# A change to a kernel

A Trainium2 kernel in Tile. Each change is traced through the code before it is run; then its result is given, and at the end why.

## The inputs

The reference program's inputs, by name, type and shape:

~~~text
x: float32 [8, 100, 512]
ctx_1024: float32 [8, 722, 512]
L0_attn_Wi: float32 [512, 512]
L0_attn_bi: float32 [512]
L0_attn_Wg: float32 [512, 512]
L0_attn_bg: float32 [512]
L0_attn_Wo: float32 [512, 512]
L0_attn_bo: float32 [512]
L0_xattn_gamma_media: float32 [512]
L0_xattn_beta_media: float32 [512]
L0_xattn_gamma_lat: float32 [512]
L0_xattn_beta_lat: float32 [512]
L0_xattn_Wq: float32 [512, 1024]
L0_xattn_bq: float32 [1024]
L0_xattn_Wkv: float32 [512, 2048]
L0_xattn_bkv: float32 [2048]
L0_xattn_Wo: float32 [1024, 512]
L0_xattn_bo: float32 [512]
L0_ffn_Wr: float32 [512, 8]
L0_ffn_br: float32 [8]
L0_ffn_W1: float32 [8, 512, 2048]
L0_ffn_W2: float32 [8, 2048, 512]
~~~

## The kernel

This version passes the check below. Parts that the changes do not touch are left out, as marked.

~~~python
from contextlib import ExitStack, nullcontext
import concourse.bass as bass
import concourse.tile as tile
from concourse import mybir
from concourse.masks import make_identity
from concourse._compat import with_exitstack
F32 = mybir.dt.float32
FR = mybir.dt.float32r
F16 = mybir.dt.float16
I32 = mybir.dt.int32
U32 = mybir.dt.uint32
AF = mybir.ActivationFunctionType
# ... lines 13 to 16 left out
P = 128
B, TQ, D = 8, 100, 512
NT = B * TQ
KD = D // P
M = 722
S = M + TQ
# ... lines 23 to 25 left out
NE, FF = 8, 2048
EPS = 1e-5
# ... lines 28 to 30 left out
HALF = 384, 416
NTT = 7
GROUPS = (0, (128, 128)), (256, (128, 128)), (512, (128, 128, 32))
MANUAL = {mybir.EngineType.PE, mybir.EngineType.DVE, mybir.EngineType.Activation}
class Rows:
    def __init__(me, kern, u, j):
        me.kern, me.nc = kern, kern.nc
        me.u, me.j, me.n = u, j, GROUPS[u % 3][1][j]
        me.c = slice(j * P, j * P + me.n)
    def products(me):
# ... lines 41 to 53 left out
        me.s = sp.rearrange("p a c -> p (a c)")[:, :S]
        me.a = me.kern.ap.tile([P, 950], F32, tag="a", name=f"a{u}_{j}")
# ... lines 56 to 62 left out
        me.s = me.a[:, :S]
    def max(me):
        n = me.n
        me.mx = me.kern.small.tile([P, 1], F32, tag="mx", name="mx")[:n]
        me.sm = me.kern.small.tile([P, 1], F32, tag="sm", name="sm")[:n]
        me.nc.vector.tensor_reduce(me.mx, me.s[:n], AX.X, ALU.max)
        me.nc.vector.tensor_scalar(me.mx, me.mx, -SCALE, None, ALU.mult)
    def exp(me):
        me.nc.scalar.activation(me.a[:me.n, :S], me.s[:me.n], AF.Exp, bias=me.mx, scale=SCALE, accum_out=me.sm)
# ... lines 72 to 76 left out
    def turn(me):
        n = me.n
        me.t = {}
        for k0, k1 in ((0, 4), (4, 7)) if n == P else ((0, 7),):
            t = me.kern.tr(f"at{me.u}_{me.j}_{k0}")
            if n < P:
                t = t.rearrange("p k n -> p (k n)")[:, :NKT * n].rearrange("p (k n) -> p k n", n=n)
            for k in range(k0, k1):
                me.nc.tensor.transpose(t[:, k - k0, :n], me.a[:n, k * P:(k + 1) * P], me.kern.ident[:n, :n])
            me.t[k0] = t[:, :k1 - k0, :n]
    def high(me, k0, k1):
        me.nc.scalar.copy(me.at[0][:, k0:k1, me.c], me.t[k0])
    def low(me, k0, k1):
        me.nc.vector.tensor_tensor(me.at[1][:, k0:k1, me.c], me.t[k0], me.at[0][:, k0:k1, me.c].bitcast(F32), ALU.subtract)
# ... lines 91 to 96 stand in the diff
        nc = tc.nc
        self.const = ctx.enter_context(tc.tile_pool(name="const", bufs=1))
        self.dram = ctx.enter_context(tc.tile_pool(name="scratch", bufs=1, space=DRAM))
        self.ps = ctx.enter_context(tc.tile_pool(name="ps", bufs=2, space=PSUM))
        self.small = ctx.enter_context(tc.tile_pool(name="small", bufs=4))
        self.ident = self.const.tile([P, P], F32, name="ident")
        make_identity(nc, self.ident)
        self.nw = 0
        self.mhalf = self.const.tile([P, 8], F32, name="mhalf")
        nc.gpsimd.memset(self.mhalf, -0.5)
    def pools(self, st):
        return lambda n, bufs, side="left": st.enter_context(
            self.tc.tile_pool(name=n, bufs=bufs, side=side, reuse_waits="tile"))
    def big(self, name):
        return self.ps.tile([P, 2, 512], F32, tag="big", name=name)
    def acc(self, name):
        return self.ps.tile([P, 512], F32, tag="acc", name=name)
    def tr(self, name):
        return self.ps.tile([P, 4, P], F32, tag="tr", name=name)
    def split(self, hi, lo, src):
        self.nc.scalar.copy(hi, src)
        self.nc.vector.tensor_tensor(lo, src, hi.bitcast(F32), ALU.subtract)
    def mm3(self, out, pairs, late=False):
# ... lines 120 to 126 stand in the diff
            self.nc.tensor.matmul(out, a, b, start=(q == 0), stop=(q == 3 * n - 1))
    def rows_bcast(self, pool, src, n, parts, name):
        t = pool.tile([parts, n], F32, name=name)
        self.nc.sync.dma_start(t, src.rearrange("(o n) -> o n", o=1).to_broadcast([parts, n]))
        return t
    def rstd(self, out, var, n, parts):
        self.nc.vector.tensor_scalar(out, var, EPS, None, ALU.add)
        self.nc.gpsimd.tensor_tensor(out, out, self.mhalf[:parts, :n], ALU.pow)
    def stats(self, mv, src, parts):
# ... lines 136 to 163 stand in the diff
        return raw
    def weight_pair(self, splits, i, name):
        return [splits[i % len(splits)].tile([P, 4, 512], FR, tag=t, name=f"{name}_{t[1:]}") for t in ("whi", "wlo")]
    def phase_ab(self, cst):
        nc, tc, io = self.nc, self.tc, self.io
        self.x1d = self.dram.tile([B, TQ, D], F32, name="x1d")
        self.lnd = self.dram.tile([2, B, TQ, D], F32, name="lnd")
        self.lntd = self.dram.tile([2, B, P, KD, TQ], F32, name="lntd")
        self.qpd = [self.dram.tile([P, KD, 4, ROWS], F32, name=f"qpd{i}") for i in range(2)]
        with ExitStack() as st:
            pool = self.pools(st)
            one, t2, wp = pool("ab1", 1), pool("abt", 3), pool("abw", 3)
            a2s, ast = st.enter_context(ExitStack()), st.enter_context(ExitStack())
            a2 = self.pools(a2s)("a2", 2, "right")
            wa = self.pools(ast)("wa", 1, "right")
            def col(src, n, name):
# ... lines 180 to 222 stand in the diff
            gl = self.rows_bcast(one, io["gl"], D, TQ, "gl")
# ... lines 224 to 295 stand in the diff
                        pt = [self.acc(f"qp{hp}{dt}{hf}{j}") for j in range(2)]
                    else:
                        pt = self.big(f"qp{hp}{dt}{hf}")
                        pt = [pt[:, j, :] for j in range(2)]
                    stg = sp.tile([P, 4, 2, TQ], F32, tag="s", name=f"stg{hp}{dt}{hf}")
                    for j in range(2):
                        h = (2 * hp + j) % 4
                        self.mm3(pt[j][:, :400], [((w[0][:, h, d], w[1][:, h, d]), (q[0][:, j, c], q[1][:, j, c]))])
                    for j in range(2):
# ... lines 305 to 339 stand in the diff
            q_heads(0, 1)
# ... lines 341 to 346 stand in the diff
            self.prep(0, 1)
            q_keys(2, 0)
            self.prep(0, 2)
            q_keys(3, 0)
            self.prep(0, 3)
            q_heads(2, 1)
            self.prep(0, 4)
            q_heads(3, 1)
            self.prep(0, 5)
            raw = one.tile([P, KD, NT], F32, tag="T1", name="qraw0")
            self.load_queries(0, raw)
            self.load_queries(1)
            q_keys(1, 1)
            self.split_queries(0, one.tile([P, KD, NT], FR, tag="T0", name="q_0"), raw)
            self.first_rows = [Rows(self, 0, j) for j in range(2)]
            for r in self.first_rows:
                r.products()
# ... lines 364 to 366 left out
            q_keys(2, 1)
            q_keys(3, 1)
    def media(self, cst):
# ... lines 370 to 372 left out
        self.gm = self.rows_bcast(gb, self.io["gm"], D, P, "gm")
        self.bm = self.rows_bcast(gb, self.io["bm"], D, P, "bm")
        self.raws, self.xts, self.qs, self.qraws = {}, {}, {}, {}
    def load_rows(self, b):
        for kt in range(6):
            n = min(P, M - kt * P)
            self.raws[b, kt] = self.rawp.tile([P, D], F32, tag="raw", name=f"raw{b}_{kt}")
            self.nc.sync.dma_start(self.raws[b, kt][:n], self.io["ctx"][b, kt * P:kt * P + n, :])
    def load_latents(self, b):
        self.xts[b] = [(self.xtb if b % 2 else self.xta).tile([P, KD, S], FR, tag=f"xt{i}", name=f"xt{i}_{b}") for i in range(2)]
        for i in range(2):
            self.nc.sync.dma_start(self.xts[b][i][:, :, M:].bitcast(F32), self.lntd[i, b])
    def load(self, b):
        self.load_latents(b)
        self.load_rows(b)
    def load_queries(self, u, raw=None):
        r0, rows = GROUPS[u % 3]
        n = sum(rows)
        if raw is None:
            raw = self.qraws[u] = (self.qrp if u % 2 else self.qp).tile([P, KD, 288], F32, tag="qraw", bufs=1, name=f"qraw{u}")
        self.nc.sync.dma_start(raw[:, :, :n], self.qpd[u // 12][:, :, u // 3 % 4, r0:r0 + n])
    def split_queries(self, u, t, raw):
        n = sum(GROUPS[u % 3][1])
        self.nc.scalar.copy(t[:, :, :n], raw[:, :, :n])
        self.nc.vector.tensor_tensor(t[:, :, 320:576], raw[:, :, :256], t[:, :, :256].bitcast(F32), ALU.subtract)
# ... lines 398 to 414 stand in the diff
        with ExitStack() as st:
            pool = self.pools(st)
            self.xtb, self.qp, two, xnp, otp, one = pool("cxtb", 1), pool("cq", 2), pool("c2", 2), pool("cxn", 9), pool("cot", 2), pool("c1", 1)
            self.init_slots(one)
            raws, xts, xns = self.raws, self.xts, {}
            def keys(b, kt):
                if kt == 6:
                    n = S - 6 * P
                    t = xnp.tile([P, D], FR, tag="x6", bufs=2, name=f"x6_{b}")
                    nc.gpsimd.memset(t[32:64].bitcast(F32), 0.0)
                    for i in range(2):
                        nc.sync.dma_start(t[64 * i:64 * i + n].bitcast(F32), self.lnd[i, b, 6 * P - M:])
                    xns[b, kt] = t
                    return
                t = [xnp.tile([P, D], FR, tag=f"xn{i}", name=f"xn{i}_{b}_{kt}") for i in range(2)]
                xns[b, kt] = t
                n = min(P, M - kt * P)
                nc.scalar.copy(t[0][:n], raws[b, kt][:n])
                if kt == 5:
                    for i in range(2):
                        nc.sync.dma_start(t[i][n:].bitcast(F32), self.lnd[i, b, :P - n])
            def keys_low(b, kt):
                if kt < 6:
                    n = min(P, M - kt * P)
# ... lines 439 to 444 left out
            class Values:
                def __init__(me, u, at):
                    me.u, me.at, me.b, me.n = u, at, u // 3, sum(GROUPS[u % 3][1])
                    me.ot = otp.tile([P, KD, 288], F32, tag="ot", name=f"ot{u}")
                    me.o = {}
                def products(me, dt):
                    at, n = me.at, me.n
                    d = slice(dt * P, (dt + 1) * P)
                    o = me.o[dt] = self.acc(f"o{me.u}_{dt}")[:, :n]
                    for kt in range(6):
                        x = xns[me.b, kt]
                        nc.tensor.matmul(o, x[1][:, d], at[0][:, kt, :n], start=(kt == 0), stop=False)
                        nc.tensor.matmul(o, x[0][:, d], at[1][:, kt, :n], start=False, stop=False)
                        nc.tensor.matmul(o, x[0][:, d], at[0][:, kt, :n], start=False, stop=False)
                    x = xns[me.b, 6]
                    nc.tensor.matmul(o, x[:118, d], at[0][:118, 6, :n], start=False, stop=False)
                    nc.tensor.matmul(o, x[:54, d], at[1][:54, 6, :n], start=False, stop=True)
                def copy(me, dt):
                    (nc.scalar.copy if dt % 2 else nc.vector.tensor_copy)(me.ot[:, dt, :me.n], me.o[dt])
                    if dt == KD - 1 and me.u < 3 * B - 1:
                        me.store()
                def store(me):
                    r0, t0 = GROUPS[me.u % 3][0], me.b * TQ
                    cut = min(max(HALF[0] - t0, 0), TQ)
                    for half, a, z in ((0, 0, cut), (1, cut, TQ)):
# ... lines 470 to 478 left out
                        for h0, h1, q0, q1 in runs:
# ... lines 480 to 483 left out
                            else:
                                o = h0 * TQ - r0
                                src = me.ot[:, :, o:o + (h1 - h0) * TQ].rearrange("p k (h q) -> p k h q", q=TQ)
                                for k in range(KD):
                                    nc.sync.dma_start(dst[:, k], src[:, k, :, q0:q1])
            class Norms:
                def __init__(me, u):
                    b = u // 3 + 1
                    me.tiles = [(raws[b, kt], min(P, M - kt * P)) for kt in range(u % 3 * 2, u % 3 * 2 + 2)] if b < B else []
                def stats(me):
                    if not me.tiles:
                        return
                    me.mv = self.small.tile([P, 2, 2], F32, tag="mv2", name="mv2")
                    me.r = self.small.tile([P, 2], F32, tag="r2", name="r2")
                    st = self.small.tile([P, 2, 6], F32, tag="st2", name="st2")
                    n = min(n for x, n in me.tiles)
                    for i, (x, n) in enumerate(me.tiles):
                        nc.vector.bn_stats(st[:n, i, :], x[:n])
                    for i, (x, n) in enumerate(me.tiles):
                        nc.vector.bn_aggr(me.mv[:n, i, :], st[:n, i, :])
                    if n == P:
                        self.rstd(me.r, me.mv[:, :, 1], 2, P)
                    else:
                        for i, (x, n) in enumerate(me.tiles):
                            self.rstd(me.r[:n, i:i + 1], me.mv[:n, i, 1:2], 1, n)
                def center(me):
                    for i, (x, n) in enumerate(me.tiles):
                        nc.vector.scalar_tensor_tensor(x[:n], x[:n], me.mv[:n, i, 0:1], self.gm[:n], ALU.subtract, ALU.mult)
                def scale(me):
                    for i, (x, n) in enumerate(me.tiles):
                        nc.vector.scalar_tensor_tensor(x[:n], x[:n], me.r[:n, i:i + 1], self.bm[:n], ALU.mult, ALU.add)
# ... lines 515 to 521 stand in the diff
                    self.load_latents(b + 1)
                if (u + 1) % 3 == 0 and b + 2 < B:
                    self.load_rows(b + 2)
                self.fill_slots(u - 3)
                if u == 15:
                    self.load_consts()
                at = [two.tile([P, NKT, 288], FR, tag=f"at{i}", name=f"at{i}_{u}") for i in range(2)]
                r = [Rows(self, u, j) for j in range(len(GROUPS[u % 3][1]))] if u else self.first_rows
                for i in r:
                    i.at = at
                kts = ((0, 1, 2), (3, 4, 5, 6), ())[u % 3]
                if not u:
                    queries(1)
                    r[0].turn()
                    r[0].put(0, 4)
                    r[0].put(4, 7)
# ... lines 538 to 544 left out
                if u > 1:
                    norm.scale()
                    norm = Norms(u + 1)
# ... lines 548 to 588 left out
                if u == 1:
                    norm.scale()
                    norm = Norms(2)
# ... lines 592 to 625 left out
            norm = Norms(0)
# ... lines 627 to 629 left out
            with tc.manual_schedule(engines=MANUAL):
                for u in range(3 * B):
                    at, norm = unit(u, v, norm)
# ... lines 633 to 637 left out
    def load_consts(self):
        nc, io, c = self.nc, self.io, self.const
# ... lines 640 to 644 left out
    def init_slots(self, one):
        nc = self.nc
        W, NO = D + 4, 6
# ... lines 648 to 659 left out
    def phase_de(self):
        nc, tc, io = self.nc, self.tc, self.io
        NO, W = 6, D + 4
# ... lines 663 to 674 left out
            xs = one.tile([P, NTT, W], F32, name="xs")
            slot = one.tile([P, NTT], U32, name="slot")
# ... lines 677 to 682 left out
    def dense(self, wp, xs, slot, eo, nov, more):
        nc, tc, io = self.nc, self.tc, self.io
        W, NO, V = D + 4, 6, nc.vector
# ... lines 686 to 689 left out
            def load(i):
                half, h = i // H, i % H
                n = HALF[half]
                raws[half, h] = []
                for j in range(2):
                    t = orp.tile([P, 2, HALF[1]], F32, tag="oraw", name=f"oraw{half}{h}{j}")[:, :, :n]
                    self.before = nc.sync.dma_start(t, self.otd[half][:, 2 * j:2 * j + 2, h, :]).ins
                    raws[half, h].append(t)
            def weight(i, src, name):
                raw = wp[0][i % 2].tile([P, 4, 512], F32, tag="wraw", name=name + "_raw")
                nc.sync.dma_start(raw, src)
                hi = wp[1][i].tile([P, 4, 512], FR, tag="whi", name=name + "_hi")
# ... lines 702 to 788 left out
                mv = small.tile([P, 2], F32, tag="mv", name="mv")[:n]
# ... lines 790 to 792 left out
            def turn(t):
                n = rows(t)
                ps = self.tr(f"xr{t}")
                for k in range(KD):
                    nc.tensor.transpose(ps[:, k, :n], xs[:n, t, k * P:(k + 1) * P], self.ident[:n, :n])
                xrT[t] = two.tile([P, KD, P], F32, tag="xrT", bufs=1, name=f"xrT{t}")
                nc.scalar.copy(xrT[t][:, :, :n], ps[:, :, :n])
# ... lines 800 to 1019 left out
    def experts(self, wp, xs, slot, eo, nov):
        nc, tc, io = self.nc, self.tc, self.io
        W = D + 4
        with ExitStack() as st:
            pool = self.pools(st)
            two, three = pool("x2", 2), pool("x3", 3)
            raws, expert_of = {}, {}
            sp = [mybir.EngineType.SP]
            def load(j, end):
                for n in range(self.nw, min(j + 8, end)):
                    i, c = n // 8, n % 8
                    if i >= NE and i not in expert_of:
                        expert_of[i] = nc.values_load(eo[0:1, i - NE:i - NE + 1], engines=sp, min_val=0, max_val=NE - 1)
                    w = io["W1" if c < 4 else "W2"]
                    w = w[i] if i < NE else w[bass.ds(expert_of[i], 1)].rearrange("o d f -> (o d) f")
                    w = w[:, c * 512:(c + 1) * 512] if c < 4 else w[(c - 4) * 512:(c - 3) * 512, :]
                    raws[n] = self.weight_raw(wp[0], n, w.rearrange("(k p) f -> p k f", p=P), f"w{n}")
                    self.nw = n + 1
            splits = dict(enumerate(self.first[1]))
            def split(j, end):
                for n in range(self.ns, min(j + 1, end)):
                    load(n, end)
                    hi, lo = splits[n] = self.weight_pair(wp[1], n, f"w{n}")
                    raw = raws.pop(n)
                    self.split(hi, lo, raw)
                    self.ns = n + 1
            rows = {}
            over = two.tile([P, 6], U32, tag="over", bufs=1, name="over")
            def fetch(i):
                x = rows[i] = two.tile([P, W], F32, tag="xb", bufs=4, name=f"xb{i}")
                if i < NE:
                    nc.sync.dma_start(x, self.xsd[i * P:(i + 1) * P, :])
                else:
                    nc.gpsimd.indirect_dma_start(
                        out=x, out_offset=None, in_=self.xsd[:, :], in_offset=bass.IndirectOffsetOnAxis(ap=over[:, i - NE:i - NE + 1], axis=0),
                        bounds_check=(NE + 1 + NTT) * P - 1, oob_is_err=False)
            def normal(i):
                x, y = rows[i], self.bn.tile([P, D], F32, tag="bn", name=f"bn{i}")
                nc.scalar.activation(y, x[:, :D], AF.Identity, bias=x[:, D + 2:D + 3], scale=x[:, D + 3:])
# ... lines 1059 to 1071 stand in the diff
                    if c == 1:
                        finish()
                    if c == 2 and i == 0:
                        fetch(0)
                        fetch(1)
                    if c > 1 and 2 * i + c - 2 < NTT:
                        scatter_over(2 * i + c - 2)
                    if c == 0 and i == NE - 3:
# ... lines 1080 to 1083 left out
                    a = self.big(f"h{i}_{c}")[:, 0, :]
                    self.mm3(a, [((xT[0][:, k, :], xT[1][:, k, :]), (w[0][:, k, :], w[1][:, k, :])) for k in range(KD)], i == c == 0)
                    hs[c] = three.tile([P, 512], F32, tag="h", name=f"h{i}_{c}")
                    nc.scalar.activation(hs[c], a, AF.Gelu)
                    if c:
                        turn(c - 1)
                y = self.acc(f"y{i}")
                for c in range(4):
                    if c == (0 if i else 2) and nxt is not None:
                        xn = normal(nxt)
                    split(8 * i + c + 6, end)
# ... lines 1095 to 1101 left out
                    for k in range(4):
                        ah, al, bh, bl = hT[c][0][:, k, :], hT[c][1][:, k, :], w[0][:, k, :], w[1][:, k, :]
# ... lines 1104 to 1124 left out
            st = self.first[0]
            with tc.manual_schedule(engines=MANUAL | {mybir.EngineType.SP, mybir.EngineType.Pool}):
                for i in range(NE + 2):
                    st = block(i, st, i + 1 if i < NE + 1 else None, NE + 1)
# ... lines 1129 to 1143 left out
def kernel(**inputs):
# ... lines 1145 to 1163 left out
    arrays, io = {}, {}
    for name, v in host.items():
        v = np.ascontiguousarray(v)
        arrays["in_" + name] = v
        io[name] = nc.dram_tensor("in_" + name, v.shape, mybir.dt.from_np(v.dtype), kind="ExternalInput").ap()
    io["out"] = nc.dram_tensor("out", (NT, D), F32, kind="ExternalOutput").ap()
# ... lines 1170 to 1173 left out
~~~

## The check

Each version is built for the chip and then run in the instruction-level simulator with its race detector on. The run must end, and the outputs must be finite and agree with the reference within bounds. A version can fail by a data race, a semaphore race, a deadlock, NaN or inf, wrong values, a read of memory that it has not written, or a refusal by the build. The simulator fills memory that was never written with NaN and refuses most reads of bytes that still belong to an earlier tile. Tile gives a tile its slot at its first write; tiles of one tag take their slots in the order in which the code first writes them, while other ready work may be reordered; a deadlock over slots is found when the kernel is built.

## Change 1, to the kernel above

~~~diff
--- before.py
+++ after.py
@@ -91,6 +91,44 @@
     def put(me, k0, k1):
         me.high(k0, k1)
         me.low(k0, k1)
+class Norm:
+    def __init__(me, kern, x, n, twice=False):
+        me.kern, me.nc, me.x, me.n, me.twice = kern, kern.nc, x, n, twice
+    def stats(me):
+        me.st = me.kern.small.tile([P, 6], F32, tag="st", name="st")[:me.n]
+        me.nc.vector.bn_stats(me.st, me.x)
+    def rstd(me):
+        me.mv = me.kern.small.tile([P, 2], F32, tag="mv", name="mv")[:me.n]
+        me.r = me.kern.small.tile([P, 1], F32, tag="r", name="r")[:me.n]
+        me.nc.vector.bn_aggr(me.mv, me.st)
+        if me.twice:
+            me.nc.vector.tensor_scalar(me.r, me.mv[:, 1:2], 1.0 + EPS, EPS * EPS, ALU.mult, ALU.add)
+        else:
+            me.nc.vector.tensor_scalar(me.r, me.mv[:, 1:2], EPS, None, ALU.add)
+        me.nc.gpsimd.tensor_tensor(me.r, me.r, me.kern.mhalf[:me.n, :1], ALU.pow)
+    def plain(me):
+        me.nc.vector.tensor_scalar(me.x, me.x, me.mv[:, 0:1], me.r, ALU.subtract, ALU.mult)
+    def center(me, out, g):
+        me.out = out
+        me.nc.vector.scalar_tensor_tensor(out, me.x, me.mv[:, 0:1], g, ALU.subtract, ALU.mult)
+    def scale(me, b):
+        me.nc.vector.scalar_tensor_tensor(me.out, me.out, me.r, b, ALU.mult, ALU.add)
+class Turn:
+    def __init__(me, kern, hi, lo, src, parts, name):
+        me.kern, me.hi, me.lo, me.src, me.n, me.name = kern, hi, lo, src, parts, name
+    def turn(me):
+        t = me.kern.tr(me.name)
+        for k in range(KD):
+            me.kern.nc.tensor.transpose(t[:, k, :me.n], me.src[:, k * P:(k + 1) * P], me.kern.ident[:me.n, :me.n])
+        me.t = t[:, :, :me.n]
+    def high(me):
+        me.kern.nc.scalar.copy(me.hi, me.t)
+    def low(me):
+        me.kern.nc.vector.tensor_tensor(me.lo, me.t, me.hi.bitcast(F32), ALU.subtract)
+    def put(me):
+        me.turn()
+        me.high()
+        me.low()
 class Kern:
     def __init__(self, ctx, tc, io):
         self.tc, self.nc, self.io = tc, tc.nc, io
@@ -120,7 +158,7 @@
         n = len(pairs)
         todo = [(i, j) for i in range(n) for j in (0, 1, 2)]
         if late:
-            todo.sort(key=lambda p: p[1] == 0)
+            todo.sort(key=lambda p: -p[1])
         for q, (i, j) in enumerate(todo):
             (ah, al), (bh, bl) = pairs[i]
             a, b = ((al, bh), (ah, bl), (ah, bh))[j]
@@ -136,28 +174,6 @@
         st = self.small.tile([P, 6], F32, tag="st", name="st")
         self.nc.vector.bn_stats(st[:parts], src)
         self.nc.vector.bn_aggr(mv, st[:parts])
-    def norm(self, out, src, parts, act=False):
-        mv = self.small.tile([P, 2], F32, tag="mv", name="mv")[:parts]
-        r = self.small.tile([P, 1], F32, tag="r", name="r")[:parts]
-        self.stats(mv, src, parts)
-        self.rstd(r, mv[:, 1:2], 1, parts)
-        if act:
-            self.nc.vector.scalar_tensor_tensor(mv[:, 0:1], mv[:, 0:1], -1.0, r, ALU.mult, ALU.mult)
-            self.nc.scalar.activation(out, src, AF.Identity, bias=mv[:, 0:1], scale=r)
-        else:
-            self.nc.vector.tensor_scalar(out, src, mv[:, 0:1], r, ALU.subtract, ALU.mult)
-    def norm_affine(self, out, src, g, b, parts):
-        mv = self.small.tile([P, 2], F32, tag="mv", name="mv")[:parts]
-        r = self.small.tile([P, 1], F32, tag="r", name="r")[:parts]
-        self.stats(mv, src, parts)
-        self.rstd(r, mv[:, 1:2], 1, parts)
-        self.nc.vector.scalar_tensor_tensor(out, src, mv[:, 0:1], g, ALU.subtract, ALU.mult)
-        self.nc.vector.scalar_tensor_tensor(out, out, r, b, ALU.mult, ALU.add)
-    def transpose_split(self, hi, lo, src, parts, name):
-        t = self.tr(name)
-        for k in range(KD):
-            self.nc.tensor.transpose(t[:, k, :parts], src[:, k * P:(k + 1) * P], self.ident[:parts, :parts])
-        self.split(hi, lo, t[:, :, :parts])
     def weight_raw(self, raws, i, src, name):
         raw = raws[i % len(raws)].tile([P, 4, 512], F32, tag="wraw", name=name + "_raw")
         self.nc.sync.dma_start(raw, src)
@@ -180,43 +196,47 @@
                 t = one.tile([P, n], F32, name=name)
                 nc.scalar.dma_start(t, src.rearrange("(t p) -> p t", p=P), allow_slow_non_contiguous=True)
                 return t
+            class Weight:
+                def __init__(me, hi, lo, parts, name):
+                    me.hi, me.lo, me.raw = hi, lo, []
+                    for i, src in enumerate(parts):
+                        me.raw.append(wp.tile([P] + list(src.shape[1:]), F32, tag="wraw", name=f"{name}_raw{i}"))
+                        nc.sync.dma_start(me.raw[i], src)
+                def high(me, i):
+                    nc.scalar.copy(me.hi[i], me.raw[i])
+                def low(me, i, eng=nc.vector):
+                    eng.tensor_tensor(me.lo[i], me.raw[i], me.hi[i].bitcast(F32), ALU.subtract)
             def piece(w, et, name):
-                raw = wp.tile([P, KD, 256], F32, tag="wraw", name=name + "_raw")
-                nc.sync.dma_start(raw, io[w][:, et * 256:(et + 1) * 256].rearrange("(k p) e -> p k e", p=P))
                 t = [wa.tile([P, KD, 256], FR, name=f"{name}_{i}") for i in range(2)]
-                nc.scalar.copy(t[0], raw)
-                (nc.gpsimd if name == "wg0" else nc.vector).tensor_tensor(t[1], raw, t[0].bitcast(F32), ALU.subtract)
-                return t
+                return Weight([t[0]], [t[1]], [io[w][:, et * 256:(et + 1) * 256].rearrange("(k p) e -> p k e", p=P)], name)
             def weight(src, name):
                 hi = wp.tile([P, 4, 512], FR, tag="whi", name=name + "_hi")
                 lo = wp.tile([P, 4, 512], FR, tag="wlo", name=name + "_lo")
+                k = [slice(0, 2), slice(2, 4)]
+                w = Weight([hi[:, i, :] for i in k], [lo[:, i, :] for i in k], [src[:, i, :] for i in k], name)
+                w.all = hi, lo
+                return w
+            def split(w):
                 for i in range(2):
-                    raw = wp.tile([P, 2, 512], F32, tag="wraw", name=f"{name}_raw{i}")
-                    k = slice(2 * i, 2 * i + 2)
-                    nc.sync.dma_start(raw, src[:, k, :])
-                    self.split(hi[:, k, :], lo[:, k, :], raw)
-                return hi, lo
+                    w.high(i)
+                    w.low(i)
             xnT = [one.tile([P, KD, NT], FR, tag=f"T{i}", name=f"xnT{i}") for i in range(2)]
             def load_x(p):
-                x = a2.tile([TQ, 2, D], F32, tag="x", name=f"x{p}")
+                x = a2.tile([TQ, 2, D], F32, tag="x", bufs=3, name=f"x{p}")
                 nc.sync.dma_start(x, io["x"][2 * p:2 * p + 2].rearrange("b t d -> t b d"))
                 return x
-            def norm_x(p, x):
-                for j in range(2):
-                    b = 2 * p + j
-                    xn = a2.tile([TQ, D], F32, tag="xn", name=f"xn{b}")
-                    self.norm(xn, x[:, j, :], TQ, act=p > 1)
-                    c = slice(b * TQ, (b + 1) * TQ)
-                    self.transpose_split(xnT[0][:, :, c], xnT[1][:, :, c], xn, TQ, f"xnp{b}")
             xs = [load_x(0), load_x(1)]
             bg, bi = col(io["bg"], 4, "bg"), col(io["bi"], 4, "bi")
-            norm_x(0, xs[0])
-            wg = [piece("WgT", 0, "wg0")]
-            wi = [piece("WiT", 0, "wi0")]
-            norm_x(1, xs[1])
-            wg.append(piece("WgT", 1, "wg1"))
-            wi.append(piece("WiT", 1, "wi1"))
-            xs = [load_x(2), load_x(3)]
+            wg, wi = [], []
+            for et in range(2):
+                wg.append(piece("WgT", et, f"wg{et}"))
+                wi.append(piece("WiT", et, f"wi{et}"))
+            xs += [load_x(2), load_x(3)]
+            ins = [Norm(self, xs[b // 2][:, b % 2, :], TQ) for b in range(B)]
+            turns = []
+            for b in range(B):
+                c = slice(b * TQ, (b + 1) * TQ)
+                turns.append(Turn(self, xnT[0][:, :, c], xnT[1][:, :, c], ins[b].x, TQ, f"xnp{b}"))
             wo = weight(io["WoT"].rearrange("(k p) e -> p k e", p=P), "wo")
             bq = col(io["bq"], H, "bq")
             bo = self.rows_bcast(one, io["bo"], D, TQ, "bo")
@@ -224,72 +244,97 @@
             bl = self.rows_bcast(one, io["bl"], D, TQ, "bl")
             box = self.rows_bcast(one, io["box"], D, TQ, "box")
             hT = [[t2.tile([P, 2, NT], FR, tag=f"h{i}", name=f"hT{i}_{p}") for i in range(2)] for p in range(2)]
-            def gates(hf, et):
-                c = slice(hf * 400, hf * 400 + 400)
-                e = slice(et % 2 * P, (et % 2 + 1) * P)
-                pt = self.big(f"ug{hf}{et}")
-                for i, w in ((1, wg[et // 2]), (0, wi[et // 2])):
-                    self.mm3(pt[:, i, :400], [((w[0][:, k, e], w[1][:, k, e]), (xnT[0][:, k, c], xnT[1][:, k, c])) for k in range(KD)])
-                g = a2.tile([P, 2, 400], F32, tag="g", name=f"g{hf}{et}")
-                g, u = g[:, 0, :], g[:, 1, :]
-                nc.scalar.activation(g, pt[:, 1, :400], AF.Sigmoid, bias=bg[:, et:et + 1])
-                nc.vector.tensor_scalar(u, g, -1.0, 1.0, ALU.mult, ALU.add)
-                nc.vector.scalar_tensor_tensor(u, pt[:, 0, :400], bi[:, et:et + 1], u, ALU.add, ALU.mult)
-                nc.vector.memset(g.rearrange("p (b t) -> p b t", t=TQ)[:, :, 0:1], 0.0)
-                h = a2.tile([P, 400], F32, tag="h", name=f"h{hf}{et}")
-                nc.vector.tensor_tensor_scan(h, g, u, 0.0, ALU.mult, ALU.add)
-                t = hT[et // 2]
-                self.split(t[0][:, et % 2, c], t[1][:, et % 2, c], h)
+            class Gate:
+                def __init__(me, hf, et):
+                    me.hf, me.et, me.c = hf, et, slice(hf * 400, hf * 400 + 400)
+                def products(me):
+                    e, et = slice(me.et % 2 * P, (me.et % 2 + 1) * P), me.et
+                    me.pt = self.big(f"ug{me.hf}{et}")
+                    for i, w in ((1, wg[et // 2]), (0, wi[et // 2])):
+                        self.mm3(me.pt[:, i, :400], [((w.hi[0][:, k, e], w.lo[0][:, k, e]), (xnT[0][:, k, me.c], xnT[1][:, k, me.c])) for k in range(KD)], late=True)
+                def scan(me):
+                    pt, et = me.pt, me.et
+                    g = a2.tile([P, 2, 400], F32, tag="g", name=f"g{me.hf}{et}")
+                    g, u = g[:, 0, :], g[:, 1, :]
+                    nc.scalar.activation(g, pt[:, 1, :400], AF.Sigmoid, bias=bg[:, et:et + 1])
+                    nc.vector.tensor_scalar(u, g, -1.0, 1.0, ALU.mult, ALU.add)
+                    nc.vector.scalar_tensor_tensor(u, pt[:, 0, :400], bi[:, et:et + 1], u, ALU.add, ALU.mult)
+                    nc.vector.memset(g.rearrange("p (b t) -> p b t", t=TQ)[:, :, 0:1], 0.0)
+                    me.h = a2.tile([P, 400], F32, tag="h", name=f"h{me.hf}{et}")
+                    nc.vector.tensor_tensor_scan(me.h, g, u, 0.0, ALU.mult, ALU.add)
+                def split(me):
+                    t = hT[me.et // 2]
+                    self.split(t[0][:, me.et % 2, me.c], t[1][:, me.et % 2, me.c], me.h)
+            class Latents:
+                def __init__(me, b):
+                    me.b, me.c = b, slice(b * TQ, (b + 1) * TQ)
+                def load(me):
+                    me.x = a2.tile([TQ, D], F32, tag="xr", name=f"xr{me.b}")
+                    nc.sync.dma_start(me.x, io["x"][me.b])
+                    nc.gpsimd.tensor_tensor(me.x, me.x, bo, ALU.add)
+                def products(me):
+                    c, w = me.c, wo.all
+                    me.load()
+                    me.o = self.acc(f"o{me.b}")
+                    self.mm3(me.o[:TQ], [((hT[k // 2][0][:, k % 2, c], hT[k // 2][1][:, k % 2, c]), (w[0][:, k, :], w[1][:, k, :])) for k in range(KD)])
+                def norm(me):
+                    b = me.b
+                    nc.vector.tensor_tensor(me.x, me.x, me.o[:TQ], ALU.add)
+                    n = Norm(self, me.x, TQ, twice=True)
+                    n.stats()
+                    n.rstd()
+                    me.y = a2.tile([TQ, D], F32, tag="y", name=f"lat{b}")
+                    n.center(me.y, gl)
+                    n.scale(bl)
+                    z = a2.tile([TQ, D], F32, tag="z", bufs=1, name=f"x1_{b}")
+                    nc.gpsimd.tensor_tensor(z, me.x, box, ALU.add)
+                    nc.sync.dma_start(self.x1d[b], z)
+                def turn(me):
+                    if not lnT:
+                        lnT.extend(one.tile([P, KD, NT], FR, tag=f"T{i}", name=f"lnT{i}") for i in range(2))
+                    me.t = Turn(self, lnT[0][:, :, me.c], lnT[1][:, :, me.c], me.y, TQ, f"lnp{me.b}")
+                    me.t.put()
+                def rows(me):
+                    b = me.b
+                    t = [a2.tile([TQ, D], FR, tag=f"ln{i}", bufs=1, name=f"ln{i}_{b}") for i in range(2)]
+                    nc.scalar.copy(t[0], me.y)
+                    nc.gpsimd.tensor_tensor(t[1], me.y, t[0].bitcast(F32), ALU.subtract)
+                    for i in range(2):
+                        nc.sync.dma_start(self.lnd[i, b], t[i].bitcast(F32))
+                        nc.sync.dma_start(self.lntd[i, b], lnT[i][:, :, me.c].bitcast(F32))
+            hT = [[t2.tile([P, 2, NT], FR, tag=f"h{i}", name=f"hT{i}_{p}") for i in range(2)] for p in range(2)]
             lnT = []
-            def latents(b):
-                if not lnT:
-                    lnT.extend(one.tile([P, KD, NT], FR, tag=f"T{i}", name=f"lnT{i}") for i in range(2))
-                c = slice(b * TQ, (b + 1) * TQ)
-                x = a2.tile([TQ, D], F32, tag="xr", name=f"xr{b}")
-                nc.sync.dma_start(x, io["x"][b])
-                nc.gpsimd.tensor_tensor(x, x, bo, ALU.add)
-                o = self.acc(f"o{b}")
-                self.mm3(o[:TQ], [((hT[k // 2][0][:, k % 2, c], hT[k // 2][1][:, k % 2, c]), (wo[0][:, k, :], wo[1][:, k, :])) for k in range(KD)])
-                nc.vector.tensor_tensor(x, x, o[:TQ], ALU.add)
-                z = a2.tile([TQ, D], F32, tag="z", bufs=1, name=f"x1_{b}")
-                nc.gpsimd.tensor_tensor(z, x, box, ALU.add)
-                nc.sync.dma_start(self.x1d[b], z)
-                y = a2.tile([TQ, D], F32, tag="y", name=f"lat{b}")
-                self.norm(y, x, TQ, act=True)
-                self.norm_affine(y, y, gl, bl, TQ)
-                return y
-            def latents2(b, y):
-                c = slice(b * TQ, (b + 1) * TQ)
-                self.transpose_split(lnT[0][:, :, c], lnT[1][:, :, c], y, TQ, f"lnp{b}")
-                t0 = a2.tile([TQ, D], FR, tag="ln0", bufs=1, name=f"ln0_{b}")
-                t1 = a2.tile([TQ, D], FR, tag="ln1", bufs=1, name=f"ln1_{b}")
-                nc.scalar.copy(t0, y)
-                nc.gpsimd.tensor_tensor(t1, y, t0.bitcast(F32), ALU.subtract)
-                for i, t in ((0, t0), (1, t1)):
-                    nc.sync.dma_start(self.lnd[i, b], t.bitcast(F32))
-                    nc.sync.dma_start(self.lntd[i, b], lnT[i][:, :, c].bitcast(F32))
             wqk = {}
             qTs = {}
             def qk_weights(hh):
                 cw = slice(hh * 512, hh * 512 + 512)
                 wqk[hh] = (weight(io["Wq"][:, cw].rearrange("(k p) e -> p k e", p=P), f"wq{hh}"),
                            weight(io["WkT"][cw, :].rearrange("(h p) d -> p h d", p=P), f"wk{hh}"))
+            class Heads:
+                def __init__(me, hp, hf):
+                    me.hp, me.c = hp, slice(hf * 400, hf * 400 + 400)
+                    me.name = f"q{hp}_{hf}"
+                def products(me):
+                    hp, c, w = me.hp, me.c, wqk[me.hp // 2][0].all
+                    if hp not in qTs or c.start == 0:
+                        qTs[hp] = [t2.tile([P, 2, NT], FR, tag=f"h{i}", name=f"qT{i}_{hp}") for i in range(2)]
+                    me.pt = self.big(me.name)
+                    for j in range(2):
+                        e = slice((2 * hp + j) % 4 * P, ((2 * hp + j) % 4 + 1) * P)
+                        self.mm3(me.pt[:, j, :400], [((w[0][:, k, e], w[1][:, k, e]), (lnT[0][:, k, c], lnT[1][:, k, c])) for k in range(KD)])
+                def split(me):
+                    q = qTs[me.hp]
+                    for j in range(2):
+                        h = 2 * me.hp + j
+                        nc.scalar.activation(q[0][:, j, me.c], me.pt[:, j, :400], AF.Identity, bias=bq[:, h:h + 1])
+                        nc.vector.scalar_tensor_tensor(q[1][:, j, me.c], me.pt[:, j, :400], bq[:, h:h + 1], q[0][:, j, me.c].bitcast(F32), ALU.add, ALU.subtract)
             def q_heads(hp, hf):
-                if hf == 0:
-                    qTs[hp] = [t2.tile([P, 2, NT], FR, tag=f"h{i}", name=f"qT{i}_{hp}") for i in range(2)]
+                q = Heads(hp, hf)
+                q.products()
+                q.split()
+            def q_keys(hp, hf, between=()):
                 c = slice(hf * 400, hf * 400 + 400)
-                w = wqk[hp // 2][0]
-                pt = self.big(f"q{hp}_{hf}")
-                for j in range(2):
-                    e = slice((2 * hp + j) % 4 * P, ((2 * hp + j) % 4 + 1) * P)
-                    self.mm3(pt[:, j, :400], [((w[0][:, k, e], w[1][:, k, e]), (lnT[0][:, k, c], lnT[1][:, k, c])) for k in range(KD)])
-                for j in range(2):
-                    h = 2 * hp + j
-                    nc.scalar.activation(qTs[hp][0][:, j, c], pt[:, j, :400], AF.Identity, bias=bq[:, h:h + 1])
-                    nc.vector.scalar_tensor_tensor(qTs[hp][1][:, j, c], pt[:, j, :400], bq[:, h:h + 1], qTs[hp][0][:, j, c].bitcast(F32), ALU.add, ALU.subtract)
-            def q_keys(hp, hf):
-                c = slice(hf * 400, hf * 400 + 400)
-                w, q = wqk[hp // 2][1], qTs[hp]
+                w, q = wqk[hp // 2][1].all, qTs[hp]
                 for dt in range(KD):
                     d = slice(dt * P, (dt + 1) * P)
                     if dt % 2:
@@ -305,35 +350,117 @@
                         eng = nc.scalar.copy if j else nc.vector.tensor_copy
                         eng(stg[:, :, j, :], pt[j][:, :400].rearrange("p (b q) -> p b q", q=TQ))
                     nc.sync.dma_start(self.qpd[hf][:, dt, :, hp * 200:(hp + 1) * 200], stg.rearrange("p b j q -> p b (j q)"))
-            gates(0, 0)
-            gates(0, 1)
-            norm_x(2, xs[0])
-            gates(0, 2)
-            norm_x(3, xs[1])
-            gates(0, 3)
-            ys = {}
-            for b in range(4):
-                gates(1, b)
-                if b > 1:
-                    latents2(b - 2, ys[b - 2])
-                ys[b] = latents(b)
+                    for f in between[dt:dt + 1]:
+                        f()
+            G = {(hf, et): Gate(hf, et) for hf in range(2) for et in range(4)}
+            L = [Latents(b) for b in range(B)]
+            with tc.manual_schedule(engines=MANUAL):
+                for b in (0, 2):
+                    for i in (b, b + 1):
+                        ins[i].stats()
+                    for i in (b, b + 1):
+                        ins[i].rstd()
+                wg[0].high(0)
+                wg[0].low(0, nc.gpsimd)
+                for b in range(4):
+                    ins[b].plain()
+                    turns[b].turn()
+                    turns[b].high()
+                for b in range(4):
+                    turns[b].low()
+                wi[0].high(0)
+                wi[0].low(0)
+                G[0, 0].products()
+                wg[1].high(0)
+                wg[1].low(0)
+                for b in (4, 5):
+                    ins[b].stats()
+                for b in (4, 5):
+                    ins[b].rstd()
+                wi[1].high(0)
+                wi[1].low(0, nc.gpsimd)
+                G[0, 0].scan()
+                G[0, 1].products()
+                for b in (4, 5):
+                    ins[b].plain()
+                G[0, 0].split()
+                for b in (6, 7):
+                    ins[b].stats()
+                for b in (6, 7):
+                    ins[b].rstd()
+                for b in (4, 5):
+                    turns[b].put()
+                G[0, 1].scan()
+                G[0, 2].products()
+                for b in (6, 7):
+                    ins[b].plain()
+                G[0, 1].split()
+                for b in (6, 7):
+                    turns[b].put()
+                G[0, 2].scan()
+                G[0, 3].products()
+                G[0, 2].split()
+                for i in range(2):
+                    wo.high(i)
+                    wo.low(i, nc.gpsimd)
+                G[1, 0].products()
+                G[0, 3].scan()
+                G[0, 3].split()
+                L[0].products()
+                G[1, 0].scan()
+                G[1, 0].split()
+                G[1, 1].products()
+                L[0].norm()
+                L[1].products()
+                G[1, 1].scan()
+                G[1, 1].split()
+                L[0].turn()
+                L[0].rows()
+                G[1, 2].products()
+                L[1].norm()
+                L[2].products()
+                L[1].turn()
+                L[1].rows()
+                G[1, 2].scan()
+                G[1, 2].split()
+                L[3].products()
+                L[2].norm()
+                G[1, 3].products()
+                L[3].norm()
+                L[2].turn()
+                L[2].rows()
+                L[3].turn()
+                G[1, 3].scan()
+                G[1, 3].split()
+                L[3].rows()
             ast.close()
             sp = pool("stg", 4)
             qk_weights(0)
-            ys[4] = latents(4)
-            latents2(2, ys[2])
-            ys[5] = latents(5)
-            latents2(3, ys[3])
-            q_heads(0, 0)
-            ys[6] = latents(6)
-            latents2(4, ys[4])
-            ys[7] = latents(7)
-            q_heads(1, 0)
-            latents2(5, ys[5])
-            q_keys(0, 0)
-            latents2(6, ys[6])
-            q_keys(1, 0)
-            latents2(7, ys[7])
+            Q = {hp: Heads(hp, 0) for hp in range(2)}
+            with tc.manual_schedule(engines=MANUAL):
+                for w in wqk[0]:
+                    for i in range(2):
+                        w.high(i)
+                        w.low(i, nc.gpsimd)
+                Q[0].products()
+                L[4].products()
+                Q[0].split()
+                Q[1].products()
+                L[4].norm()
+                L[5].products()
+                Q[1].split()
+                L[4].turn()
+                L[4].rows()
+                L[6].products()
+                L[5].norm()
+                L[7].products()
+                L[6].norm()
+                L[5].turn()
+                L[5].rows()
+                q_keys(0, 0, [L[7].norm, L[6].turn, L[6].rows])
+                L[7].turn()
+                L[7].rows()
+                q_keys(1, 0)
             a2s.close()
             self.media(cst)
             self.load(0)
@@ -341,6 +468,8 @@
             q_heads(1, 1)
             q_keys(0, 1)
             qk_weights(1)
+            for w in wqk[1]:
+                split(w)
             q_heads(2, 0)
             self.prep(0, 0)
             q_heads(3, 0)
@@ -398,17 +527,18 @@
         if n > 256:
             self.nc.vector.tensor_tensor(t[:, :, 288:320], raw[:, :, 256:288], t[:, :, 256:288].bitcast(F32), ALU.subtract)
         self.qs[u] = t
-    def media_norm(self, b, kt):
-        n = min(P, M - kt * P)
-        x = self.raws[b, kt][:n]
-        self.norm_affine(x, x, self.gm[:n], self.bm[:n], n)
     def media_turn(self, b, kt):
         n = min(P, M - kt * P)
         c = slice(kt * P, kt * P + n)
-        self.transpose_split(self.xts[b][0][:, :, c], self.xts[b][1][:, :, c], self.raws[b, kt][:n], n, f"xp{b}_{kt}")
+        return Turn(self, self.xts[b][0][:, :, c], self.xts[b][1][:, :, c], self.raws[b, kt][:n], n, f"xp{b}_{kt}")
     def prep(self, b, kt):
-        self.media_norm(b, kt)
-        self.media_turn(b, kt)
+        n = min(P, M - kt * P)
+        x = Norm(self, self.raws[b, kt][:n], n)
+        x.stats()
+        x.rstd()
+        x.center(x.x, self.gm[:n])
+        x.scale(self.bm[:n])
+        self.media_turn(b, kt).put()
     def phase_c(self, cst):
         nc, tc, io = self.nc, self.tc, self.io
         self.otd = [self.dram.tile([P, KD, H, n], F32, name=f"otd{i}") for i, n in enumerate(HALF)]
@@ -515,7 +645,7 @@
             def turn_media(u, i):
                 b = u // 3 + 1
                 if b < B:
-                    self.media_turn(b, u % 3 * 2 + i)
+                    self.media_turn(b, u % 3 * 2 + i).put()
             def unit(u, v, norm):
                 b = u // 3
                 if u % 3 == 0 and b + 1 < B:
@@ -1059,13 +1189,13 @@
                 return y
             def begin(i, y):
                 xT = [two.tile([P, KD, P], FR, tag=f"bT{j}", name=f"bT{j}_{i}") for j in range(2)]
-                self.transpose_split(xT[0], xT[1], y, P, f"bx{i}")
+                Turn(self, xT[0], xT[1], y, P, f"bx{i}").put()
                 return xT
             def block(i, xT, nxt, last):
                 hT, hs, out, end = {}, {}, None, 8 * (last + 1)
                 def turn(c):
                     t = [two.tile([P, 4, P], FR, tag=f"hT{c}{j}", bufs=1, name=f"hT{j}_{i}_{c}") for j in range(2)]
-                    self.transpose_split(t[0], t[1], hs[c], P, f"hx{i}_{c}")
+                    Turn(self, t[0], t[1], hs[c], P, f"hx{i}_{c}").put()
                     hT[c] = t
                 for c in range(4):
                     split(8 * i + c + 2, end)
~~~

### Trace

1. Hunks in order.
 - New classes `Norm` (`small` tags `st`, `mv`, `r`; DVE and Pool) and `Turn` (tag `tr`; PE, ACT, DVE).
 - `mm3`: the `late` sort key becomes `-p[1]`.
 - `norm`, `norm_affine`, `transpose_split` are removed.
 - `Weight`, `piece`, `weight`, `split`: the `wraw` DMAs are issued at construction, the splits later. Tag `x` gets `bufs=3`, and four `x` tiles are loaded up front.
 - `Gate`, `Latents`, `Heads`: tags `big`, `acc`, `g`, `h`, `xr`, `y`, `z`, `ln0/1`, `h0/h1`, `T0/T1`. `hT` is created twice.
 - Phase AB's order is written out in two `tc.manual_schedule(engines=MANUAL)` blocks covering PE, DVE and ACT.
 - `wqk[1]` is split after loading. `prep`, `media_turn`, `begin` and the experts' `turn` use the new classes.

2. `Norm` arithmetic. For `twice`, normalising twice gives the factor 1/sqrt(v+e) times 1/sqrt(v/(v+e)+e), which is 1/sqrt(v(1+e)+e²). The code computes `mv*(1.0+EPS) + EPS*EPS`, then pow -0.5. The mean after the first normalisation is 0, so `center` with the original mean is right. The values agree.

3. `mm3` with `late`: the keys 0, -1, -2 put all j=2 (high by high) first, then j=1, then j=0. `start=(q == 0)` still falls on the first matmul issued and `stop` on the last, so the sum holds the same three products. In the gates this lets the low parts arrive last. Closed by the `start`/`stop` expression.

4. `small`, four slots. `rstd` for inputs 0 to 3 holds four `mv` and four `r`; `plain` 0 to 3 is written before `rstd` 4 and 5, so slots free up in order. Inputs 6 and 7 follow `plain` 4 and 5. No shortage.

5. `x` with three slots for four tiles. `load_x(3)` needs the slot of `x0`, whose last readers are the transposes of `turns[0]` and `turns[1]`. These need only `x0`, `rstd` 0 and 1, and `ident`. They do not depend on `x3`, so the DMA only waits.

6. `wraw`, three slots: `wg0, wi0, wg1, wi1, wo0, wo1`. `wi1` waits for `wg[0].low` on Pool, which needs `wg[0].high`, the first ACT work in the block. `wo0` waits for `wi[0].low`, written after `turns[3].low`, which needs only `x0` and `x1`. `wo1` waits for `wg[1].low`, on DVE after `G[0, 0].products`. None of these needs the DMA that waits on it.

7. `tr`, two slots, in the first loop: `turns[2].turn()` comes in the code before `turns[0].low()`. Can this lock? PE holds at turn 2 until DVE runs `low` 0. DVE runs `plain` 0 to 3 first; these need bn statistics and Pool's pow, not PE beyond the transposes' own reads. `low` 0 then needs `high` 0 on ACT, which needs only turn 0. Each engine keeping its own code order, it advances.

8. The doubled `hT`. Both lists ask for tags `h0` and `h1` in `abt`, three slots. The first list is never written, and a tile gets its slot at its first write. The closures read the name `hT` at call time, so all use the second list. Two live tiles per tag fit in three.

9. `xnT` and `lnT`. Both come from `one = pool("ab1", 1)` with `tag=f"T{i}"`, and neither passes `bufs`. Each tag therefore has one slot, and `lnT` can first be written only when the last read of `xnT` is done. `xnT` is read in every `Gate.products` through `xnT[0][:, k, me.c]`; the last in the block is `G[1, 3].products()`. The first write of `lnT[0]` is `high` inside `L[0].turn()`, through `me.t.put()`.

10. Order in the code around it: `L[0].norm`, `L[1].products`, `G[1,1].scan`, `G[1,1].split`, `L[0].turn`, `L[0].rows`, `G[1,2].products`, `L[1].norm`, `L[2].products`, `L[1].turn`, ..., `L[3].products`, `L[2].norm`, `G[1,3].products`. So `lnT` is first written well before the last read of `xnT` is issued. In the removed form `latents2(0, ys[0])` also stood before `gates(1, 3)`, but no manual block surrounded it, so the later gate could be pulled forward. Now PE, DVE and ACT are all in `MANUAL`.

11. Is there a cycle, or does PE get to `G[1, 3].products` while ACT waits? Engine by engine:
 - ACT: `L[0]`'s `high` waits for slot T0, hence for `G[1, 3].products`.
 - DVE: `L[0]`'s `low` reads `me.hi`, so it waits for that `high`. `L[1].norm` stands behind it on DVE.
 - PE: the transposes of `L[0]` complete, since `y0` is ready. `G[1, 2].products` needs the `big` slot of `G[1, 0]`, whose scan is earlier; it goes. `L[2].products` needs the `acc` slot of `o0`, released by `L[0].norm`; it goes. Then `L[1].turn` transposes `y1`, written by `L[1].norm` on DVE. PE waits there.
 - `G[1, 3].products` is behind `L[1].turn` on PE.
 The circle is closed: PE `L[1].turn` → DVE `L[1].norm` → DVE `L[0]` low → ACT `L[0]` high → release of `xnT` → PE `G[1, 3].products` → PE `L[1].turn`.

12. Could another slot of T0 or a partial release break it? `xnT[0]` and `lnT[0]` are whole tiles `[P, KD, NT]` in one slot, and `G[1, 3]` reads columns 400 to 800 of `xnT` itself. `self.pools` gives `reuse_waits="tile"`, and a release depends on all accessors. Nothing printed gives `lnT` a second slot.

13. Remaining places. In the second block `lnT` is already held and `Q[0]`, `Q[1]` use `big` twice with splits following. `q_keys` takes `between[dt:dt + 1]`, which is empty for the default tuple. `prep` normalises in place through `center(x.x, ...)` and `scale`, as before. Calls to `Turn(...).put()` write high before low reads it.

14. Weighing. Step 11 is a cycle over a slot among three engines held to code order; it does not depend on timing. No race or value error was found ahead of it. The forecast is a deadlock over the `T0` slot, most likely reported while the kernel is built.

Verdict before the run: it deadlocks (chance of passing: 6 in 100).

### Result

The version deadlocked.

~~~text
DeadlockException: Deadlock detected!
Tile wq1_hi_1237 (needed by I-1249, InstTensorCopy from kernel.py::206) is waiting for a slot of tag 'whi' of pool 'abw' (bufs=3); all of that tag's slots are held by wk0_hi_746, wo_hi_123, wq0_hi_740.
Tile xr3_627 (needed by I-628, InstDMACopy from kernel.py::273) is waiting for a slot of tag 'xr' of pool 'a2' (bufs=2); all of that tag's slots are held by xr1_506, xr2_587.
Tile wk1_raw1_1247 (needed by I-1248, InstDMACopy from kernel.py::204) is waiting for a slot of tag 'wraw' of pool 'abw' (bufs=3); all of that tag's slots are held by wk1_raw0_1245, wq1_raw0_1239, wq1_raw1_1241.
Tile lnT0_531 (needed by I-538, InstTensorCopy from kernel.py::125) is waiting for a slot of tag 'T0' of pool 'ab1' (bufs=1); all of that tag's slots are held by xnT0_93.
If the tiles on a line above must be live at the same time, raise bufs= for their tag or give some of them another tag.
  line 1300, in kernel: with tile.TileContext(nc) as tc:
~~~

## Trying a fix

Step 11: lnT0_531, needed by I-538, is its refused write; T0's one slot is held by xnT0_93. The xr3_627 line follows from it. Likewise `Q[1].split()` needs an `h0` slot of `hT`, held until `L[7].products()`, whose `acc` slot awaits `L[5].norm()` behind that split on DVE.

~~~diff
--- before.py
+++ after.py
@@ -415,7 +415,8 @@
                 G[1, 1].scan()
                 G[1, 1].split()
+                G[1, 2].products()
+                G[1, 3].products()
                 L[0].turn()
                 L[0].rows()
-                G[1, 2].products()
                 L[1].norm()
                 L[2].products()
@@ -426,5 +427,4 @@
                 L[3].products()
                 L[2].norm()
-                G[1, 3].products()
                 L[3].norm()
                 L[2].turn()
@@ -449,5 +449,4 @@
                 L[4].norm()
                 L[5].products()
-                Q[1].split()
                 L[4].turn()
                 L[4].rows()
@@ -455,4 +454,5 @@
                 L[5].norm()
                 L[7].products()
+                Q[1].split()
                 L[6].norm()
                 L[5].turn()
~~~

Every read of `xnT` now stands before the first write of `lnT`. `G[1, 2]` and `G[1, 3]` take the two `big` slots that the scans of `G[1, 0]` and `G[1, 1]` free. `Q[1]` keeps one `big` slot until `L[7].products()`, and `q_keys` first needs the other, freed by `Q[0].split()`. No tile grows. The risk left is a fault in later phases or left-out lines that the deadlock hid. Chance of passing: 84 in 100.

The patched version passed the check.

The pass bears out the new call order for the build and the simulator; the patched version was not run on a chip. The patch cures the slot cycle. It gives up writing `L[0].turn()` ahead of `G[1, 2].products()` and `Q[1].split()` ahead of `L[4].turn()`, and `Q[1]` holds its `big` slot longer. No run tested the moves in the first block and the move in the second apart, so the need for the `Q[1]` move rests on the code.

## Why change 1 failed

The rule is that an old tile's last use must be reachable on every engine held to written order without work that needs the new tile in its slot. It comes from the single slot of `T0` and from `MANUAL`. Before the change, `latents2(0, ...)` also stood before `gates(1, 3)`, but outside a manual block, so the gate could be moved ahead.

The `h0` cycle has a cause of its own in the code, though no message reported it. Tags `h0` and `h1` of `abt` have three slots each, and `qTs[1]` is the fourth tile after the two `hT` tiles and `qTs[0]`. It can be written only after `L[7].products()` has read `hT[0]`. The removed form had this order, with `latents(7)` before `q_heads(1, 0)`; the change put `Q[1].split()` ahead of it.

On a chip. The build stops while the instructions are being ordered, so no program exists and nothing reaches a chip.

The trace in hindsight. Step 11 decided it, on the slot facts of steps 9 and 10. Step 8 counts too few tiles: tags `h0` and `h1` also serve the `qT` lists, so with `qTs[1]` four tiles share three slots, and step 13 clears `Q[1]` by its `big` slots alone. Steps 7 and 11 took a manual block to hold each listed engine to code order, and step 14 left that open; the deadlock and the pass after reordering support it. The trace named no second fault and so missed the `h0` cycle of the second block, which the code shows but no run showed alone. The other waiting tiles in the message were not predicted.

To carry over. When code is put into a manual schedule, find each tag with more tiles than slots and check that the last use of the old tile can be issued, with each engine in written order, without first needing work that waits for the first write of the tile that takes its slot.
